# A change to a kernel

A Trainium2 kernel in raw Bass. Each change is traced through the code before it is run; then its result is given, and at the end why.

## The inputs

From the reference program:

~~~python
kernel_name = 'mk_seq_preln_d4_jaxref_r8_6b16f7'
~~~

The reference program's inputs, by name, type and shape:

~~~text
L0_attn_x: float32 [8, 512, 128]
L0_attn_Wq: float32 [128, 128]
L0_attn_Wk: float32 [128, 64]
L0_attn_Wv: float32 [128, 64]
L0_attn_memory: float32 [64, 64]
L0_attn_memory_norm: float32 [64]
L0_attn_memory_weight: float32 [1]
L0_ffn_gate_v: float32 [8, 128]
L0_ffn_gate_g: float32 [8]
L0_ffn_gate_b: float32 [8]
L0_ffn_w1_v: float32 [8, 512, 128]
L0_ffn_w1_g: float32 [8, 512]
L0_ffn_b1: float32 [8, 512]
L0_ffn_w2_v: float32 [8, 128, 512]
L0_ffn_w2_g: float32 [8, 128]
L0_ffn_b2: float32 [8, 128]
L1_attn_qK: float32 [128, 128]
L1_attn_qV: float32 [128, 128]
L1_attn_kK: float32 [128, 128]
L1_attn_kV: float32 [128, 128]
L1_attn_vK: float32 [128, 128]
L1_attn_vV: float32 [128, 128]
L1_attn_pK: float32 [128, 128]
L1_attn_pV: float32 [128, 128]
L1_attn_fK: float32 [512, 128]
L1_attn_fV: float32 [512, 128]
L1_ffn_Wg: float32 [128, 6]
L1_ffn_bg: float32 [6]
L1_ffn_W1: float32 [6, 128, 256]
L1_ffn_b1: float32 [6, 256]
L1_ffn_W2: float32 [6, 256, 128]
L1_ffn_b2: float32 [6, 128]
L2_attn_fw_in_w: float32 [512, 128]
L2_attn_fw_conv_w: float32 [256, 1, 4]
L2_attn_fw_conv_b: float32 [256]
L2_attn_fw_xproj_w: float32 [40, 256]
L2_attn_fw_dt_w: float32 [256, 8]
L2_attn_fw_dt_b: float32 [256]
L2_attn_fw_Alog: float32 [256, 16]
L2_attn_fw_Dp: float32 [256]
L2_attn_fw_out_w: float32 [128, 256]
L2_attn_bw_in_w: float32 [512, 128]
L2_attn_bw_conv_w: float32 [256, 1, 4]
L2_attn_bw_conv_b: float32 [256]
L2_attn_bw_xproj_w: float32 [40, 256]
L2_attn_bw_dt_w: float32 [256, 8]
L2_attn_bw_dt_b: float32 [256]
L2_attn_bw_Alog: float32 [256, 16]
L2_attn_bw_Dp: float32 [256]
L2_attn_bw_out_w: float32 [128, 256]
L2_attn_proj_w: float32 [128, 256]
L2_attn_proj_b: float32 [128]
L2_attn_ln_w: float32 [128]
L2_attn_ln_b: float32 [128]
L2_ffn_gate_W: float32 [128, 8]
L2_ffn_W1: float32 [8, 128, 64]
L2_ffn_b1: float32 [8, 64]
L2_ffn_W2: float32 [8, 64, 128]
L2_ffn_b2: float32 [8, 128]
L2_ffn_Ws1: float32 [128, 64]
L2_ffn_bs1: float32 [64]
L2_ffn_Ws2: float32 [64, 128]
L2_ffn_bs2: float32 [128]
L2_ffn_route_scale: float32 []
L3_attn_Wq: float32 [128, 128]
L3_attn_Wk: float32 [128, 128]
L3_attn_Wv: float32 [128, 128]
L3_ffn_gate_w: float32 [16, 128]
L3_ffn_expert_bias: float32 [16]
L3_ffn_w_gate: float32 [16, 128, 128]
L3_ffn_w_up: float32 [16, 128, 128]
L3_ffn_w_down: float32 [16, 128, 128]
L3_ffn_shared_gate_w: float32 [128, 128]
L3_ffn_shared_up_w: float32 [128, 128]
L3_ffn_shared_down_w: float32 [128, 128]
~~~

## The kernel

This version passes the check below. Parts that the changes do not touch are left out, as marked.

~~~python
from contextlib import ExitStack
import concourse.bass as bass
from concourse import mybir
F32 = mybir.dt.float32
BF16 = mybir.dt.bfloat16
ALU = mybir.AluOpType
ACT = mybir.ActivationFunctionType
AX = mybir.AxisListType
P = 128
NB = 8
L = 512
T = NB * L
# ... lines 13 to 23 left out
    def __init__(self, eng, sem, base=0):
        self.eng, self.sem, self.value = eng, sem, base
# ... lines 26 to 29 left out
def alone(eng, S):
    eng.sem_inc(S.passed, 1)
def stage_setup(nc, S, inp, fs):
    pending, clears = S.pending, S.clears
    S.pending, S.clears, S.n_cleared = [], [], len(clears)
# ... lines 35 to 73 left out
def layer_norm(nc, S, src, dst, aside=None, affine=None):
    call = S.ln_calls
    S.ln_calls += 1
    pending, clears, primes = S.pending, S.clears, S.primes
    S.pending, S.clears, S.primes = [], [], []
# ... lines 79 to 195 left out
    call = S.ln_calls
    S.ln_calls += 1
    pending, primes = S.pending, S.primes
    S.pending, S.primes = [], []
    clears, S.clears = S.clears, []
# ... lines 201 to 304 left out
def mixture(nc, S, f):
# ... lines 306 to 320 left out
    call = S.ln_calls
    S.ln_calls += 1
    pending, clears, primes = S.pending, S.clears, S.primes
    S.pending, S.clears, S.primes = [], [], []
# ... lines 325 to 328 left out
    with ExitStack() as ctx:
# ... lines 330 to 373 left out
        def _(pe):
# ... lines 375 to 430 left out
            for n in range(NB * U + LAG):
# ... lines 432 to 445 left out
                if n >= LAG:
# ... lines 447 to 449 left out
                    elif u == 0:
# ... lines 451 to 475 left out
        def _(act):
            def grade(n):
# ... lines 478 to 480 left out
                elif kind == "softmax":
# ... lines 482 to 521 left out
        def _(dve):
# ... lines 523 to 539 left out
            def rank_step(n, k):
                t = quarter(n)
                if k == 0:
# ... lines 543 to 545 left out
                    elif kind == "sigmoid_bias":
# ... lines 547 to 549 left out
                elif k <= E:
# ... lines 551 to 557 left out
                elif k == E + 1:
                    step(nc.vector.tensor_reduce(rank[:, t, :], beats[:, t, :, :], AX.X, ALU.add))
                elif k == E + 2:
                    target = gate[:, t, 0:E] if kind == "mask" else picked[:, t, :]
                    step(nc.vector.tensor_scalar(target, rank[:, t, :], float(K), None, ALU.is_lt))
                elif k <= E + 8:
# ... lines 564 to 568 left out
                    elif k == E + 4 and kind == "sigmoid":
                        step(nc.vector.tensor_scalar(picked[:, t, :], picked[:, t, :], f.route_scale, None, ALU.mult))
                    elif k == E + 5:
                        step(nc.vector.tensor_reduce(total[:, t], picked[:, t, :], AX.X, ALU.add))
                    elif k == E + 6:
                        step(nc.vector.reciprocal(total[:, t], total[:, t]))
                    elif k == E + 7:
                        step(nc.vector.tensor_tensor(gate[:, t, 0:E], picked[:, t, :], wide(total, t), ALU.mult))
                    elif k == E + 8 and f.factor != 1.0:
                        step(nc.vector.tensor_scalar(gate[:, t, 0:E], gate[:, t, 0:E], f.factor, None, ALU.mult))
                elif k == E + 9:
                    step(nc.vector.tensor_copy(parts[:, t, 0:EG], gate[:, t, :]))
                elif k == E + 10:
                    step(nc.vector.tensor_tensor(rest[:, t, :], gate[:, t, :], parts[:, t, 0:EG], ALU.subtract))
                elif k == E + 11:
                    step(nc.vector.tensor_copy(parts[:, t, SELW:SELW + EG], rest[:, t, :]))
                else:
                    nc.vector.tensor_tensor(parts[:, t, 2 * SELW:2 * SELW + EG], rest[:, t, :],
                                            parts[:, t, SELW:SELW + EG], ALU.subtract).then_inc(f.parts_done, 1)
            def scale(n):
                c, u = divmod(n, U)
                k = c * G + group_of[u]
                dve.wait_ge(f.spread_done, k + 1)
                if gated:
                    dve.wait_ge(f.multiplied, n + 1)
                else:
                    dve.wait_ge(f.activated, n + 1)
                if n >= R:
                    dve.wait_ge(f.used, n - R + 1)
                nc.vector.tensor_tensor(s[:, n % R, :], (m if gated else a)[:, n % R, :], spread[:, k % 2, :],
                                        ALU.mult).then_inc(f.scaled, 1)
                if u == 0 and c >= 1:
                    add(c - 1)
            def add(c):
                if f.b2 is not None:
                    dve.wait_ge(f.summed, c + 1)
                else:
                    dve.wait_ge(f.used, U * c + U)
                nc.vector.tensor_tensor(S.x[:, chunk(c)], S.x[:, chunk(c)], y[:, :], ALU.add).then_inc(f.added, 1)
            for sem, count in primes:
                dve.sem_inc(sem, count)
            for c in range(NB):
                dve.wait_ge(S.ln_mean, base + c + 1)
                nc.vector.tensor_tensor(h[:, chunk(c)], S.x[:, chunk(c)], ring[:, c % 4, :],
                                        ALU.subtract).then_inc(S.ln_centered, 1)
            dve.wait_ge(S.ln_std, call + 1)
            chain = Chain(dve, S.ln_step, 7 * call)
            nc.vector.tensor_scalar(v[:, :], var, EPS, None, ALU.add)
            chain(nc.vector.reciprocal(rstd[:, :], std[:, :]))
            chain(nc.vector.tensor_tensor(v[:, :], v[:, :], rstd[:, :], ALU.mult))
            chain(nc.vector.tensor_tensor(v[:, :], v[:, :], rstd[:, :], ALU.mult))
            chain(nc.vector.tensor_scalar(v[:, :], v[:, :], -0.5, 1.5, ALU.mult, ALU.add))
            chain(nc.vector.tensor_tensor(rstd[:, :], rstd[:, :], v[:, :], ALU.mult))
            chain(nc.vector.tensor_copy(root_parts[:, 0:NT], rstd[:, :]))
            chain(nc.vector.tensor_tensor(root_rest[:, :], rstd[:, :], root_parts[:, 0:NT], ALU.subtract))
            nc.vector.tensor_copy(root_parts[:, SELW:SELW + NT], root_rest[:, :]).then_inc(S.ln_split, 1)
            dve.wait_ge(S.ln_split, call + 1)
            nc.vector.tensor_tensor(root_parts[:, 2 * SELW:2 * SELW + NT], root_rest[:, :],
                                    root_parts[:, SELW:SELW + NT], ALU.subtract).then_inc(S.ln_rstd, 1)
            dve.wait_ge(S.ln_turned, call + 1)
            nc.vector.tensor_copy(root_rows[:, :], root_turned).then_inc(S.ln_rows, 1)
            for c in range(NB // 2):
                normalise(c)
            take_logits(0)
            for k in range(RANKS):
                rank_step(0, k)
            for c in range(NB // 2, NB):
                normalise(c)
            take_logits(1)
            for n in range(NB * U):
                if gated:
                    dve.wait_ge(f.activated, n + 1)
                    nc.vector.tensor_tensor(m[:, n % R, :], a[:, n % R, :], hid[:, 2 * (n % 2) + 1, :],
                                            ALU.mult).then_inc(f.multiplied, 1)
                    if n >= 1:
                        scale(n - 1)
                else:
                    scale(n)
                c, u = divmod(n, U)
                if c < 3:
                    for k in range(PER * u, min(PER * u + PER, RANKS)):
                        rank_step(c + 1, k)
            if gated:
                scale(NB * U - 1)
            add(NB - 1)
H, DH = 16, 8
ROWS = 9 * DH
MAX_AT = 96
MASKED = -1e30
TWO_ONES = 1.0019378662109375
BEHIND = 4
class Attention:
    pass
def new_attention(nc, S, name, KVH, causal):
    a = Attention()
    a.name, a.KVH, a.causal = name, KVH, causal
    a.scale = float(DH) ** -0.5
# ... lines 666 to 672 stand in the diff
    s, sem = State(), S.sem
    s.calls, s.causal = 0, 0
    s.stack = [[sem(f"at_stack{k}{g}") for g in range(4)] for k in range(2)]
    s.v_loaded = [sem("at_v0"), sem("at_v1")]
    s.ready = sem("at_ready")
    s.q_ready = sem("at_q_ready")
    s.k_ready = sem("at_k_ready")
    s.zeroed = sem("at_zeroed")
    s.ones = sem("at_ones")
    s.v_ready = sem("at_v_ready")
    s.scored = sem("at_scored")
    s.maxed = sem("at_maxed")
    s.max_turned = sem("at_max_turned")
# ... lines 686 to 692 stand in the diff
    s.pv_done = sem("at_pv_done")
    s.evacuated = sem("at_evacuated")
    s.pv_stored = [sem("at_pv_s0"), sem("at_pv_s1")]
    s.step = sem("at_step")
    S.at = s
    S.setup_primes += [(s.maxed, 3), (s.exp_done, 2), (s.pv_done, 2), (s.evacuated, 2)]
def attend(nc, S, a):
    s, KVH, HK = S.at, a.KVH, H // a.KVH
    call = s.calls
    s.calls += 1
    with ExitStack() as ctx:
        def sb(name, shape, dt=F32):
            return ctx.enter_context(nc.sbuf_tensor(f"{a.name}_{name}", shape, dt))
        def ps(name, shape):
            return ctx.enter_context(nc.psum_tensor(f"{a.name}_{name}", shape, F32))
        q = [sb(f"q{k}", [P, H, L], BF16) for k in range(2)]
        kk = [sb(f"k{k}", [P, KVH, L], BF16) for k in range(2)]
        v_in = [sb(f"v_in{k}", [P, TC, KVH * DH]) for k in range(2)]
        v = [sb(f"v{k}", [P, TC, KVH, 32]) for k in range(2)]
        prob = [sb(f"prob{k}", [P, 4, 2 * L]) for k in range(2)]
        top = sb("top", [P, TC, H])
        max_rest = sb("max_rest", [P, TC, 4])
        max_part = sb("max_part", [P, TC, 4, 4], BF16)
        max_row = [sb(f"max_row{k}", [16, L], BF16) for k in range(2)]
        pv_sb = [sb(f"pv_sb{k}", [P, L]) for k in range(2)]
        if a.causal:
            mask_q = sb("mask_q", [P, P], BF16)
            mask_k = sb("mask_k", [P, P], BF16)
        st = ps("st", [P, 2, 2 * L])
# ... lines 722 to 735 stand in the diff
        def steps(eng, body):
            body(0, True, False, 0)
            for b in range(1, NB):
                body(b, True, True, b % 2)
            body(NB, False, True, 0)
        def waves(b, A, B):
            for w in range(8):
                if w < BEHIND:
                    yield w, (b - 1 if B else None), w + 8 - BEHIND, 1
                else:
                    yield w, (b if A else None), w - BEHIND, 0
        nB = call * NB
        @block.sync
        def _(sp):
            def load(b, g, k, first=False):
                if first:
                    if k == 0:
                        sp.wait_ge(s.q_ready, 4 * call + g + 1)
                        sp.wait_ge(s.k_ready, 4 * call + g + 1)
                else:
                    sp.wait_ge(s.st_done, (nB + b - 2) * 32 + 8 * g + 8)
                alone(sp, S)
                n = 4 // HK
                for i in range(3):
                    r = 3 * DH * i
                    sp.dma_start(q[k][r:r + 3 * DH, 4 * g:4 * g + 4, :],
                                 a.q_rows[4 * g:4 * g + 4, :, chunk(b)].rearrange("h r n -> r h n")
                                 ).then_inc(s.stack[k][g], 16)
                    for j in range(3):
                        sp.dma_start(kk[k][r + DH * j:r + DH * j + DH, n * g:n * g + n, :],
                                     a.k_rows[n * g:n * g + n, DH * i:DH * i + DH, chunk(b)].rearrange("h r n -> r h n")
                                     ).then_inc(s.stack[k][g], 16)
            def store(b, g):
                sp.wait_ge(s.evacuated, (nB + b) * 4 + g + 3)
                alone(sp, S)
                sp.dma_start(a.pv[bass.ds(b, 1), g].rearrange("o p n -> (o p) n"),
                             pv_sb[g % 2][:, :]).then_inc(s.pv_stored[g % 2], 16)
            def load_v(b, k, first=False):
                if not first:
                    sp.wait_ge(s.v_ready, nB + b - 1)
                alone(sp, S)
                sp.dma_start(v_in[k][:, :, :], a.v[chunk(b), :].rearrange("(t p) c -> p t c", p=P)
                             ).then_inc(s.v_loaded[k], 16)
            def body(b, A, B, k):
                first = isinstance(b, int) and b == 0
                last = isinstance(b, int) and b == NB - 1
                if A and not last:
                    for g in range(2):
                        load(b + 1, g, 1 - k, first=first)
                    load_v(b + 1, 1 - k, first=first)
                for g in range(1, 4):
                    if B:
                        store(b - 1, g)
                    if A and not last and g < 3:
                        load(b + 1, g + 1, 1 - k, first=first)
                if A:
                    store(b, 0)
            for g in range(4):
                load(0, g, 0, first=True)
            load_v(0, 0, first=True)
            for r in (ROWS, ROWS + 28):
                sp.dma_start(q[1][r:r + 28, :, :], q[0][P - 28:P, :, :]).then_inc(s.zeroed, 16)
                sp.dma_start(kk[1][r:r + 28, :, :], kk[0][P - 28:P, :, :]).then_inc(s.zeroed, 16)
            sp.wait_ge(s.zeroed, 64 * call + 64)
            body(0, True, False, 0)
            for b in range(1, NB):
                body(b, True, True, b % 2)
            body(NB, False, True, 0)
            for k in range(2):
                sp.wait_ge(s.pv_stored[k], 16 * 2 * (nB + NB))
        @block.gpsimd
        def _(pool):
            for g in range(4):
                nc.gpsimd.memset(q[0][:, 4 * g:4 * g + 4, :].bitcast(F32), 0.0).then_inc(s.q_ready, 1)
                if a.causal and g == 0:
                    nc.gpsimd.memset(mask_q[:, :], 0.0).then_inc(s.step, 1)
                    nc.gpsimd.memset(mask_k[:, :], 0.0).then_inc(s.step, 1)
                    pool.wait_ge(s.step, 4 * s.causal + 2)
                    nc.gpsimd.affine_select(out=mask_q[:, :], in_=mask_q[:, :], compare_op=ALU.is_ge, fill=MASKED,
                                            base=0, pattern=[[-1, P]], channel_multiplier=1).then_inc(s.step, 1)
                    nc.gpsimd.affine_select(out=mask_k[:, :], in_=mask_k[:, :], compare_op=ALU.is_ge, fill=MASKED,
                                            base=0, pattern=[[1, P]], channel_multiplier=-1).then_inc(s.step, 1)
            nc.gpsimd.memset(max_part[:, :, :, :], 0.0).then_inc(s.max_step, 1)
            for k in range(2):
                nc.gpsimd.memset(v[k][:, :, :, :], 0.0).then_inc(s.ready, 1)
            pool.wait_ge(s.ready, 2 * call + 2)
            pool.wait_ge(s.max_step, 5 * 4 * nB + call + 1)
            for k in range(2):
                nc.gpsimd.memset(v[k][:, :, :, DH:DH + 1], 1.0).then_inc(s.ones, 1)
            pool.wait_ge(s.ones, 2 * call + 2)
            def split(b, g):
                most = top[:, :, 4 * g:4 * g + 4]
                pool.wait_ge(s.maxed, (nB + b) * 64 + 16 * g + 16 + 3)
                pool.wait_ge(s.max_turned, 4 * (nB + b) + g)
                alone(pool, S)
                chain = Chain(pool, s.max_step, 5 * (4 * (nB + b) + g) + call + 1)
                chain(nc.gpsimd.tensor_scalar(max_rest[:, :, :], most, -1.0, None, ALU.mult))
                alone(pool, S)
                chain(nc.gpsimd.tensor_copy(max_part[:, :, 0, :], max_rest[:, :, :]))
                alone(pool, S)
                chain(nc.gpsimd.tensor_tensor(max_rest[:, :, :], max_rest[:, :, :], max_part[:, :, 0, :], ALU.subtract))
                alone(pool, S)
                chain(nc.gpsimd.tensor_copy(max_part[:, :, 1, :], max_rest[:, :, :]))
                alone(pool, S)
                nc.gpsimd.tensor_tensor(max_part[:, :, 2, :], max_rest[:, :, :], max_part[:, :, 1, :], ALU.subtract
                                        ).then_inc(s.max_parts, 1)
                pool.sem_inc(s.max_step, 1)
            def body(b, A, B, k):
                if not A:
                    return
                pool.wait_ge(s.v_loaded[k], 16 * ((nB + b) // 2 + 1) if isinstance(b, int)
                             else 16 * (nB // 2) + 8 * (b - k) + 16)
                if not (isinstance(b, int) and b < 2):
                    pool.wait_ge(s.pv_done, (nB + b) * 8 - 6)
                alone(pool, S)
                nc.gpsimd.tensor_copy(v[k][:, :, :, 0:DH], v_in[k][:, :, :].rearrange("p t (h d) -> p t h d", d=DH)
                                      ).then_inc(s.v_ready, 1)
                for g in range(4):
# ... lines 854 to 864 stand in the diff
            if a.causal:
                pe.wait_ge(s.step, 4 * s.causal + 4)
            def bank_free(b, at, k):
                p = at - 3 if at != 2 else -4
                if p < 0:
                    pe.wait_ge(s.maxed, (nB + b) * 64 + TILE_AT[p + 69] - 64 + 1 + 3)
                elif p in TILE_AT:
                    pe.wait_ge(s.maxed, (nB + b) * 64 + TILE_AT[p] + 1 + 3)
                elif not (isinstance(b, int) and b == 0 and call == 0 and p == turn_slot(0)):
                    pe.wait_ge(s.max_copied, 4 * (nB + b) + p // 17)
            def score_tile(b, n, t, k):
                at = slot(4 * n + t)
                bank_free(b, at, k)
                if n % 4 == 0 and t == 0:
                    pe.wait_ge(s.stack[k][n // 4], 192 * ((nB + b) // 2 + 1) if isinstance(b, int)
                               else 96 * nB + 96 * (b - k) + 192)
                w = (t + 1) * P if a.causal else L
                last = nc.tensor.matmul(sc[:, at % 3, 0:w], q[k][0:MAX_AT, n, t * P:(t + 1) * P], kk[k][0:MAX_AT, n // HK, 0:w],
                                        start=True, stop=not a.causal)
                if a.causal:
                    last = nc.tensor.matmul(sc[:, at % 3, t * P:w], S.ident_b[:, :], mask_q[:, :], start=False, stop=True)
                last.then_inc(s.scored, 1)
            def scores_of_keys(bb, w, j, k):
# ... lines 888 to 895 stand in the diff
                    key = (2 * kp + kt) * P
                    last = nc.tensor.matmul(st[:, j % 2, col:col + wide], kk[k][:, n // HK, key:key + P],
                                            q[k][:, n, first:first + wide], start=True, stop=not a.causal)
                    if a.causal:
                        last = nc.tensor.matmul(st[:, j % 2, col:col + P], S.ident_b[:, :], mask_k[:, :],
                                                start=False, stop=True)
                last.then_inc(s.st_done, 1)
            def products(bb, w, k, kt):
                g, kp = w // 2, w % 2
                if kt == 0:
                    pe.wait_ge(s.exp_done, (nB + bb) * 32 + 4 * w + 4 + 2)
                    if kp == 0:
                        pe.wait_ge(s.evacuated, (nB + bb) * 4 + g + 2)
                    if w == 0:
                        pe.wait_ge(s.v_ready, nB + bb + 1)
                col, first, wide = SPAN[kp][kt]
                for j in range(4):
                    last = nc.tensor.matmul(pv[32 * j:32 * j + 32, first:L],
                                                v[k][:, 2 * kp + kt, (4 * g + j) // HK, :],
                                                prob[w % 2][:, j, col:col + wide], start=(kp == 0 and kt == 0),
                                                stop=(kp == 1 and kt == 1), tile_position=(0, 32 * j),
                                                skip_group_check=True)
                if kt == 1:
                    last.then_inc(s.pv_done, 1)
            def turn(b, g, at, reduced):
                pe.wait_ge(s.max_parts, 4 * (nB + b) + g + 1)
                pe.wait_ge(s.maxed, reduced)
                for t in range(TC):
                    last = nc.tensor.matmul(sc[0:16, at % 3, t * P:(t + 1) * P], max_part[:, t, :, :].rearrange("p i h -> p (i h)"),
                                            S.ident_b[:, :], start=True, stop=True)
                last.then_inc(s.max_turned, 1)
            def body(b, A, B, k):
                for w, bb, wb, odd in waves(b, A, B):
                    kb = k ^ odd
                    for j in range(4):
                        if bb is not None:
                            scores_of_keys(bb, wb, j, kb)
# ... lines 933 to 941 stand in the diff
                                turn(b - 1, 3, turn_slot(0), reduced)
                        if j % 2 == 1:
                            if w == BEHIND:
                                if B:
                                    products(b - 1, 7, k ^ 1, j // 2)
                            elif bb is not None:
                                products(bb, wb - 1, kb, j // 2)
            steps(pe, body)
        @block.scalar
        def _(act):
            def exps(bb, w):
                kp = w % 2
                act.wait_ge(s.pv_done, (nB + bb) * 8 + w + 1)
                for j in range(4):
                    act.wait_ge(s.st_done, (nB + bb) * 32 + 4 * w + j + 1)
                    nc.scalar.activation(prob[w % 2][:, j, 0:width(kp)], st[:, j % 2, 0:width(kp)], ACT.Exp,
                                         scale=a.scale).then_inc(s.exp_done, 1)
            def evacuate(bb, g):
                act.wait_ge(s.pv_done, (nB + bb) * 8 + 2 * g + 2 + 2)
                if not (isinstance(bb, int) and bb == 0 and call == 0 and g < 2):
                    act.wait_ge(s.pv_stored[g % 2], 32 * (nB + bb) + 16 * (g // 2))
                nc.scalar.activation(pv_sb[g % 2][:, :], pv[:, :], ACT.Copy).then_inc(s.evacuated, 1)
            def body(b, A, B, k):
                for w, bb, wb, odd in waves(b, A, B):
                    if bb is not None:
                        exps(bb, wb)
                        if wb % 2 == 0 and wb > 0:
                            evacuate(bb, wb // 2 - 1)
                    if w == BEHIND and B:
                        evacuate(b - 1, 3)
            steps(act, body)
        @block.vector
        def _(dve):
            for g in range(4):
                n = KVH // 4
# ... lines 977 to 984 stand in the diff
                    copy_rows(b - 1, 3)
                    return
                for n in range(H):
                    for t in range(TC):
                        w = (t + 1) * P if a.causal else L
# ... lines 990 to 1000 stand in the diff
def split3(chain, eng, src, rest, parts, between=lambda: None):
    chain(eng.tensor_copy(parts[:, 0, :], src))
    chain(eng.tensor_tensor(rest, src, parts[:, 0, :], ALU.subtract))
    between()
    chain(eng.tensor_copy(parts[:, 1, :], rest))
    return eng.tensor_tensor(parts[:, 2, :], rest, parts[:, 1, :], ALU.subtract)
def store_parts(sp, dst, c, parts, sem):
    for i in range(3):
        sp.dma_start(dst[:, DH * i:DH * i + DH, chunk(c)], parts[:, i, :]).then_inc(sem, 16)
STORES = 16 * 7
def projection_semaphores(S):
    s, sem = State(), S.sem
    s.calls, s.q_steps = 0, 0
    s.h_copied = sem("pj_h")
    s.projected = sem("pj_projected")
    s.copied = sem("pj_copied")
    s.q_parts, s.k_parts = sem("pj_q_parts"), sem("pj_k_parts")
    s.q_step, s.k_step = sem("pj_q_step"), sem("pj_k_step")
    s.stored = [sem("pj_stored0"), sem("pj_stored1")]
    S.pj = s
    S.setup_primes += [(s.copied, 3), (s.q_parts, 2), (s.k_parts, 2), (s.stored[0], STORES), (s.stored[1], STORES)]
def layer0_attention(nc, S, inp, f):
    a = new_attention(nc, S, "a0", 8, False)
    KV = a.KVH * DH
    with ExitStack() as ctx:
        def sb(name, shape, dt=F32):
            return ctx.enter_context(nc.sbuf_tensor(f"p0_{name}", shape, dt))
        w = State()
        w.loaded, w.count = S.sem("m0_loaded"), 16 * 8
        w.q, w.kv, w.mem, w.norm = sb("wq", [D, D]), sb("wkv", [D, 2 * KV]), sb("mem", [P, P]), sb("norm", [P, 2])
        S.clears += [w.mem, w.norm]
        S.pending += [(w.q[:, :], inp["L0_attn_Wq"], w.loaded), (w.kv[:, 0:KV], inp["L0_attn_Wk"], w.loaded),
                      (w.kv[:, KV:], inp["L0_attn_Wv"], w.loaded),
                      (S.w_mem[:, :], across(inp["L0_attn_memory_weight"], 1), w.loaded)]
        for g in range(2):
            S.pending += [(w.mem[KV * g:KV * g + KV, KV * g:KV * g + KV], inp["L0_attn_memory"], w.loaded),
                          (w.norm[KV * g:KV * g + KV, g:g + 1],
                           inp["L0_attn_memory_norm"].rearrange("(p o) -> p o", o=1), w.loaded)]
        layer_norm(nc, S, S.x, S.h)
        layer0_project(nc, S, a, w, f)
    attend(nc, S, a)
    combine(nc, S, a, S.x, S.w_dot[:, 0:1])
def layer0_project(nc, S, a, w, f):
    s, sem = S.pj, S.sem
    s.calls += 1
    KV = a.KVH * DH
    opened, expd, rounded, raised, k_rounded = (sem(f"m0_{n}") for n in ("opened", "exp", "q0", "high", "k0"))
    sigma, summed, inverted, widened, spread_inv, retrieved, num_copied, merged = (
        sem(f"m0_{n}") for n in ("sigma", "den", "inverted", "widened", "spread", "num", "num_copied", "merged"))
    step, k_step = sem("m0_step"), sem("m0_k_step")
    squared, counted, rooted, gained, listed, copied_out = (
        sem(f"m0_wn_{n}") for n in ("squared", "summed", "rooted", "gained", "diagonal", "spread"))
    E, HT = f.E, 4
    JOBS = 2 * E + 1
    jobs = ([f.w1[:, j * L:(j + 1) * L] for j in range(E)] + [f.w2[:, j * L:(j + 1) * L] for j in range(E)]
            + [f.router])
    def jobs_of(c):
        return range(min(3 * (c - 1), JOBS), min(3 * c, JOBS)) if c >= 1 else range(0)
    with ExitStack() as ctx:
        def sb(name, shape, dt=F32):
            return ctx.enter_context(nc.sbuf_tensor(f"p0_{name}", shape, dt))
        def ps(name, shape):
            return ctx.enter_context(nc.psum_tensor(f"p0_{name}", shape, F32))
        qf, kf = [sb(f"q{k}", [P, L]) for k in range(2)], [sb(f"k{k}", [KV, L]) for k in range(2)]
        vf = [sb(f"v{k}", [P, TC, KV]) for k in range(2)]
        qp, kp = [sb(f"qp{k}", [P, 3, L], BF16) for k in range(2)], [sb(f"kp{k}", [KV, 3, L], BF16) for k in range(2)]
        q_rest, k_rest = sb("q_rest", [P, L]), sb("k_rest", [KV, L])
        low = sb("low", [P, L])
        high, e = [sb(f"high{k}", [P, L]) for k in range(2)], [sb(f"e{k}", [P, L]) for k in range(2)]
        sg, inv, num_f = sb("sg", [P, L]), sb("inv", [P, L]), sb("num_f", [P, L])
        inv_t, inv_w = sb("inv_t", [P, TC, 2]), sb("inv_w", [P, TC, 2, KV])
        sq = [sb(f"sq{k}", [P, L]) for k in range(3)]
        diag = sb("diag", [P, E, P])
        qk_ps, v_ps = ps("qk_ps", [P, 2, L]), ps("v_ps", [P, TC, P])
        q_ps, k_ps = qk_ps[:, 0, :], qk_ps[:, 1, :]
        num, spread, den = ps("num", [P, L]), ps("spread", [P, L]), ps("den", [P, TC, 2])
        sums = ps("sums", [P, 48])
        gain_spread = qk_ps[:, :, :].rearrange("p b (e d) -> p (b e) d", d=D)
        block = ctx.enter_context(nc.Block())
        @block.sync
# ... lines 1081 to 1093 left out
        def _(pe):
# ... lines 1095 to 1122 left out
            def count_squares(n):
# ... lines 1124 to 1128 left out
                elif n < 2 * E:
# ... lines 1130 to 1274 left out
def combine(nc, S, a, dst, weight=None):
    sem, nm = S.sem, a.name
# ... lines 1277 to 1325 left out
    s, sem = State(), S.sem
# ... lines 1327 to 1337 left out
    S.pt = s
    S.setup_primes += [(s.expd, 2), (s.turned, 4), (s.taken, 2), (s.summed, 2), (s.merged, 1)]
def pattention(nc, S, name, src, keys, values, groups, a=None, merge=None):
    s, pj = S.pt, S.pj
    call = s.calls
    s.calls += 1
    nt = sum(groups)
    ng = len(groups)
    first = [sum(groups[:g]) for g in range(ng)]
# ... lines 1347 to 1351 left out
    with ExitStack() as ctx:
# ... lines 1353 to 1371 left out
        if a is not None:
            @block.sync
            def _(sp):
                with sp.Fori(0, NB // 2) as i:
                    for k in range(2):
                        c = 2 * i + k
                        sp.wait_ge(pj.copied, 3 * (pc + c) + 6)
                        alone(sp, S)
# ... lines 1380 to 1382 left out
                        alone(sp, S)
                        store_parts(sp, a.q_rows, c, qp[k], pj.stored[k])
                        sp.wait_ge(pj.k_parts, pc + c + 3)
                        alone(sp, S)
# ... lines 1387 to 1390 left out
        def _(pool):
            def copy_h(c):
                if c >= 2:
                    pool.wait_ge(s.scored, t0 + 4 * (c - 2) + 4)
                alone(pool, S)
                nc.gpsimd.tensor_copy(hc[c % 2][:, :], src[:, chunk(c)]).then_inc(s.h_copied, 1)
            def split_k(c):
# ... lines 1398 to 1400 left out
                alone(pool, S)
                chain = Chain(pool, pj.k_step, 3 * c)
                split3(chain, nc.gpsimd, kf[k][:, :], k_rest[:, :], kp[k],
                       lambda: alone(pool, S)).then_inc(pj.k_parts, 1)
# ... lines 1405 to 1459 left out
        def _(act):
            def take(c, n):
# ... lines 1462 to 1465 left out
                elif n == 1:
# ... lines 1467 to 1497 left out
        def _(dve):
# ... lines 1499 to 1516 left out
            def split_q(c, step):
# ... lines 1518 to 1526 left out
                elif step == 2:
# ... lines 1528 to 1560 left out
        S.pending = [(dst, src, s.loaded) for dst, src in loads] + S.pending
# ... lines 1562 to 1580 left out
def layer2_mamba(nc, S, inp):
    sem = S.sem
# ... lines 1583 to 1588 left out
    with ExitStack() as ctx:
# ... lines 1590 to 1644 left out
        with ExitStack() as inner:
# ... lines 1646 to 1661 left out
            bc_rows = nc.dram_tensor("a2_bc_rows", (2, 2 * STATES, L), F32).ap()
# ... lines 1663 to 1674 left out
            def wait(eng, s, value):
                if not isinstance(value, int) or value > 0:
# ... lines 1677 to 1731 left out
            def pe_unit(b, d, first, last_unit, ahead=True, projects=True):
                U = 2 * b + d
                nb, nd = (b, 1) if d == 0 else (b + 1, 0)
                for n in range(STATES):
# ... lines 1736 to 1745 left out
                    elif not first:
# ... lines 1747 to 2016 left out
        layer_norm(nc, S, S.h, S.h, affine=(small[:, 1:2], small[:, 2:3]))
def layer3_attention(nc, S, inp):
    sem = S.sem
    scale = float(D) ** -0.5
    with ExitStack() as ctx:
# ... lines 2022 to 2028 left out
        with ExitStack() as inner:
# ... lines 2030 to 2037 left out
            def _(pool):
                with pool.Fori(0, NB // 2) as i:
                    for k in range(2):
                        c = 2 * i + k
                        pool.wait_ge(projected, 3 * c + 3)
                        alone(pool, S)
# ... lines 2044 to 2162 left out
def new_mixture(S, name, kind, E, EG, K, func, units, factor=1.0, prep_steps=0):
    sem = S.sem
# ... lines 2165 to 2189 left out
def across(src, n, lo=0):
# ... lines 2191 to 2194 left out
def load_b2(S, f, b2, src, E, shared=None):
# ... lines 2196 to 2272 left out
    S = State()
# ... lines 2274 to 2276 left out
        def sem(name):
            handle = nc.alloc_semaphore(name=name)
            handles.append(handle)
            return handle
        handles = []
        S.sem = sem
        S.pending, S.clears, S.primes, S.setup_primes = [], [], [], []
        S.ln_calls = 0
        S.x = sb("x", [D, T])
        S.h = sb("h", [D, T])
        S.ones, S.mean_w, S.eps = sb("ones", [P, P]), sb("mean_w", [P, P]), sb("eps", [P, 1])
        S.ident, S.ident_b = sb("ident", [P, P]), sb("ident_b", [P, P], BF16)
        S.sel, S.sel_pair = sb("sel", [96, SELW, P], BF16), sb("sel_pair", [96, 4, P], BF16)
        S.x_loaded, S.setup_step, S.cleared = sem("x_loaded"), sem("setup_step"), sem("cleared")
        S.stored, S.passed = sem("stored"), sem("passed")
        S.ln_mean, S.ln_centered, S.ln_squared, S.ln_var = (sem(f"ln_{n}") for n in ("mean", "centered", "squared", "var"))
        S.ln_std, S.ln_rstd, S.ln_rows, S.ln_spread = (sem(f"ln_{n}") for n in ("std", "rstd", "rows", "spread"))
        S.ln_normed, S.ln_step, S.ln_turned, S.ln_split = (sem(f"ln_{n}") for n in ("normed", "step", "turned", "split"))
# ... lines 2295 to 2302 left out
        S.w_mem, S.w_dot = sb("w_mem", [P, 1]), sb("w_dot", [P, 1])
# ... lines 2304 to 2392 left out
def kernel(**inputs):
# ... lines 2394 to 2400 left out
    for name, a in laid.items():
        arrays[f"in_{name}"] = a
        aps[name] = nc.dram_tensor(f"in_{name}", a.shape, _mybir.dt.from_np(a.dtype), kind="ExternalInput").ap()
    out = nc.dram_tensor("out_xT", (D, T), F32, kind="ExternalOutput").ap()
# ... lines 2405 to 2407 left out
~~~

## The check

Each version is built for the chip and then run in the instruction-level simulator with its race detector on. The run must end, and the outputs must be finite and agree with the reference within bounds. A version can fail by a data race, a semaphore race, a deadlock, NaN or inf, wrong values, a read of memory that it has not written, or a refusal by the build. The simulator fills memory that was never written with NaN and refuses most reads of bytes that still belong to an earlier tile. The race detector takes semaphore waits and drains, with what follows from them, as order. Queue order serves between TensorE's matmuls and transposes, except in the row-tile case below; on another engine it does not order a compute instruction's write after an earlier compute instruction's read, whatever the distance. It also counts as data races, when nothing orders them, two engines on one PSUM bank and 32-partition quadrant, reads included; two matmuls from different row tiles of one tiling mode into one bank and quadrant; and two Pool instructions in which different Q7 cores both read or both write the same 16 partitions, the cores being counted from each operand's start partition. A wait on an engine's compute instruction covers its earlier compute instructions. Most reads of SBUF or PSUM bytes last written under another tensor's name are refused, padding included.

## Change 1, to the kernel above

~~~diff
--- before.py
+++ after.py
@@ -666,7 +666,6 @@
     a.q_rows = nc.dram_tensor(f"{name}_q_rows", (H, 3 * DH, T), BF16).ap()
     a.k_rows = nc.dram_tensor(f"{name}_k_rows", (KVH, 3 * DH, T), BF16).ap()
     a.v = nc.dram_tensor(f"{name}_v_rows", (T, KVH * DH), F32).ap()
-    a.max_rows = nc.dram_tensor(f"{name}_max_rows", (2, 4, 12, L), BF16).ap()
     a.pv = nc.dram_tensor(f"{name}_pv_rows", (NB, 4, P, L), F32).ap()
     return a
 def attention_semaphores(S):
@@ -686,7 +685,6 @@
     s.max_parts = sem("at_max_parts")
     s.max_copied = sem("at_max_copied")
     s.max_step = sem("at_max_step")
-    s.max_stored = sem("at_max_stored")
     s.max_loaded = [sem("at_max_l0"), sem("at_max_l1")]
     s.st_done = sem("at_st_done")
     s.exp_done = sem("at_exp_done")
@@ -722,14 +720,15 @@
         sc = ps("sc", [P, 3, L])
         pv = ps("pv", [P, L])
         block = ctx.enter_context(nc.Block())
+        TURN_AFTER = 4 if a.causal else 6
         if a.causal:
             SPAN = [[(0, 0, L), (L, P, L - P)], [(0, 2 * P, 2 * P), (2 * P, 3 * P, P)]]
         else:
             SPAN = [[(0, 0, L), (L, 0, L)]] * 2
         def slot(i):
-            return i + sum(1 for h in range(4) if i >= 16 * h + 4)
+            return i + sum(1 for h in range(4) if i >= 16 * h + TURN_AFTER)
         def turn_slot(h):
-            return 17 * h + 4
+            return 17 * h + TURN_AFTER
         TILE_AT = {slot(i): i for i in range(64)}
         def width(kp):
             return sum(w for _, _, w in SPAN[kp])
@@ -854,11 +853,10 @@
                     split(b, g)
                     pool.wait_ge(s.max_copied, 4 * (nB + b) + g + 1)
                     alone(pool, S)
-                    nc.gpsimd.dma_start(a.max_rows[k, g], max_row[g % 2][0:12, :]).then_inc(s.max_stored, 16)
-                    pool.wait_ge(s.max_stored, 64 * (nB + b) + 16 * g + 16)
-                    alone(pool, S)
-                    nc.gpsimd.dma_start(q[k][MAX_AT:MAX_AT + 3, 4 * g:4 * g + 4, :].rearrange("r h n -> r (h n)"),
-                                        a.max_rows[k, g].rearrange("(i h) n -> i (h n)", i=3)).then_inc(s.max_loaded[k], 16)
+                    for i in range(3):
+                        nc.gpsimd.dma_start(q[k][MAX_AT + i:MAX_AT + i + 1, 4 * g:4 * g + 4, :]
+                                            .rearrange("r h n -> (r h) n"), max_row[g % 2][4 * i:4 * i + 4, :]
+                                            ).then_inc(s.max_loaded[k], 16)
             steps(pool, body)
         @block.tensor
         def _(pe):
@@ -888,8 +886,7 @@
                 g, kp = w // 2, w % 2
                 n = 4 * g + j
                 if kp == 0 and j == 0:
-                    pe.wait_ge(s.max_loaded[k], 64 * ((nB + bb) // 2) + 16 * g + 16 if isinstance(bb, int)
-                               else 32 * nB + 32 * (bb - k) + 16 * g + 16)
+                    pe.wait_ge(s.max_loaded[k], 192 * ((nB + bb) // 2) + 48 * g + 48)
                 pe.wait_ge(s.exp_done, (nB + bb) * 32 + 4 * w + j + 1)
                 for kt in range(2):
                     col, first, wide = SPAN[kp][kt]
@@ -933,9 +930,9 @@
                         if A:
                             score_tile(b, 2 * w + j // 2, 2 * j % 4, k)
                             score_tile(b, 2 * w + j // 2, 2 * j % 4 + 1, k)
-                        if j == 1 and w % 2 == 0:
+                        if 2 * j + 2 == TURN_AFTER and w % 2 == 0:
                             h = w // 2
-                            reduced = (nB + b) * 64 + (16 * h + 1 + 1 if A else 0) + 3
+                            reduced = (nB + b) * 64 + (16 * h + TURN_AFTER - 3 + 1 if A else 0) + 3
                             if h > 0 and A:
                                 turn(b, h - 1, turn_slot(h), reduced)
                             elif h == 0 and B:
@@ -977,8 +974,9 @@
                 nc.vector.memset(kk[0][64:P, n * g:n * g + n, :].bitcast(F32), TWO_ONES).then_inc(s.k_ready, 1)
             def copy_rows(b, g):
                 dve.wait_ge(s.max_turned, 4 * (nB + b) + g + 1)
-                if not (isinstance(b, int) and b == 0 and call == 0 and g < 2):
-                    dve.wait_ge(s.max_stored, 16 * (4 * (nB + b) + g - 1))
+                n = 4 * (nB + b) + g - 2
+                if n >= 0:
+                    dve.wait_ge(s.max_loaded[n // 4 % 2], 192 * (n // 8) + 48 * (n % 4) + 48)
                 nc.vector.tensor_copy(max_row[g % 2][:, :], sc[0:16, turn_slot((g + 1) % 4) % 3, :]).then_inc(s.max_copied, 1)
             def body(b, A, B, k):
                 if not A:
@@ -990,11 +988,11 @@
                         dve.wait_ge(s.scored, (nB + b) * 64 + 4 * n + t + 1)
                         nc.vector.tensor_reduce(top[:, t, n:n + 1], sc[:, slot(4 * n + t) % 3, 0:w], AX.X, ALU.max
                                                 ).then_inc(s.maxed, 1)
-                    if n % 4 == 0:
-                        if n > 0:
-                            copy_rows(b, n // 4 - 1)
-                        elif B:
-                            copy_rows(b - 1, 3)
+                        if 4 * (n % 4) + t + 1 == TURN_AFTER:
+                            if n >= 4:
+                                copy_rows(b, n // 4 - 1)
+                            elif B:
+                                copy_rows(b - 1, 3)
             steps(dve, body)
     if a.causal:
         s.causal += 1
~~~

### Trace

1. Hunks in order.
 - `max_rows` DRAM tensor and semaphore `max_stored` go.
 - `TURN_AFTER` (4 causal, 6 otherwise) replaces 4 in `slot` and `turn_slot`, so the `sc` bank of each non-causal turn moves.
 - Pool: the DRAM bounce becomes three SBUF-to-SBUF DMAs per group from `max_row[g % 2]` to `q[k]` partitions 96..98, 16 each on `max_loaded[k]`. One wait and one `alone` go.
 - PE `scores_of_keys` waits 192 per batch pair plus 48 per group.
 - PE issues the turn after j with `2 * j + 2 == TURN_AFTER`, with a new `reduced`.
 - DVE `copy_rows` waits on `max_loaded` of two groups earlier.
 - DVE copies after the tile counted by `TURN_AFTER`, inside the t loop.

2. Slots, non-causal. Tiles 0..5 take slots 0..5, the turn takes 6, and tile 6 takes 7. Turns sit at 6, 23, 40, 57, and the last tiles 61, 62, 63 at 65, 66, 67. The special cases at=0,1,2 map to p+69 = 66, 67, 65, all in `TILE_AT`, with banks 0, 1, 2 matching. `p // 17` gives 0, 1, 2, 3 for the turn slots. The causal numbers are the old ones.

3. Does PE reach the turn at the right tile? Per w, 8 tiles are issued, and after j there are 8w+2j+2. At even w, j=2 gives 16h+6, and j=1 gives 16h+4. Both equal the first tile after `turn_slot(h)`.

4. Is the bank of the turn free? Slot 6 reuses bank 0 from slot 3, tile 3, whose reduction count is 4 plus 3 primes. `reduced` is 16h + 6 - 3 + 1 + 3 = 16h + 7, the same. For h=3, slot 57 follows slot 54, tile 51: count 52, and 48+4 = 52. Causal: 16h+2, as before. At b=NB, `reduced` covers every tile.

5. Who guards the skipped turn in batch 0 of call 0? Slot 9 has p=6 and takes no wait. Its bank was last read by the reduction of tile 3. The preceding slot 8 waits p=5, tile 5, whose reduction is later on DVE, so its completion covers tile 3. In call 1 the `max_copied` wait is already met, and the same cover applies.

6. DVE side. `4 * (n % 4) + t + 1 == 6` holds at n%4=1, t=1. n=1 copies (b-1, 3), n=5 copies (b, 0), n=13 copies (b, 2), each after 16h+6 tiles. The causal case is n%4=0, t=3. The copy reads `turn_slot((g + 1) % 4) % 3`: for g=0, slot 23, bank 2, where PE turned. Slot 26 then waits `max_copied` 4(nB+b)+1, the count of that copy.

7. Deadlock? Slot 9 of batch b needs the copy of (b-1, 3). DVE reaches it after tile 5, which is issued. The turn needs `max_parts` from Pool, which needs tiles of b-1 reduced, the preceding turn and, ahead of these in Pool's order, the copy of the preceding group. The copy needs a load two groups old. PE at w=2 j=0 waits for the load of group 3, whose turn was at w=0, j=2. The chain moves forward. For b=NB the turn is still at w=0 and `copy_rows(b - 1, 3)` runs.

8. Counts. Three DMAs give 48 per group and 192 per batch of one parity. nB = 8·call is even, so (nB+bb)//2 earlier batches used `max_loaded[k]`. Batch 0, g=0: 48. Batch 3, g=2, call 0: 192+96+48 = 336. Batch 7, g=3: 576+192 = 768 = 4·192. DVE: n=0 waits sem 0 at 48; n=13 is batch 3, group 1, parity 1: 192+48+48 = 288, right. Call 1, b=0, g=0: n=30, batch 7, group 2, 576+96+48 = 720, right.

9. Can increments of the next group meet a wait for an earlier one? DMAs of several groups share one semaphore, and the Trainium skill's page on DMA warns that early engine increments of a later DMA can fill the count. PE waits for load g=0 at w=4 j=0, while turn(b, 1) is issued at w=4 j=1 or 2. It waits for load 1 at w=6 j=0 before turn 2, for load 2 at the next w=0 j=0 before turn 3, and for load 3 at w=2 j=0 before the next group 0. The DMA of group n+1 needs `max_copied`, hence its turn, hence that full wait. One group is in flight at a time. The three DMAs within a group are waited on only by their total.

10. The removed `max_stored` wait held Pool until the DRAM rows landed. No DRAM row is read now. It also guarded `max_row` reuse. The new DVE wait covers n-2, and `max_turned` already implies loads up to n-1 landed. Source data: `pool.wait_ge(s.max_copied, ...)` stays before the DMAs. At the end, PE waits for group 3 of batch 7, so no DMA outlives the call unobserved.

11. Does the write of `q[k]` rows 96..98 meet an old reader? Batch b-2 was read by `scores_of_keys` well before turn(b, g) on PE, and Pool waits for the copy after that turn. `score_tile` reads only rows 0..95. The zeroing writes to `q[1]` are awaited by SP before the later stack loads, on which batch 1's scores depend. `sc`'s other readers keep their waits.

12. Layout. `max_part` is viewed as "p (i h)", so row 4i+h of `max_row` is part i of head 4g+h. The new DMA sends rows 4i..4i+3 to partition 96+i, heads 4g..4g+3: the same mapping as before. Both sides are [4, 512] BF16, with no cast.

13. Is the destination view legal? `.rearrange("r h n -> (r h) n")` merges a one-partition dim with h: row 8192 elements, count 1, and h step 512, count 4. If it keeps the flat meaning, offsets stay inside partition 96+i. The skill's DMA page says the DGE takes the partition from dim 0, and warns of later dims that step partitions. Here it is the reverse, a leading dim that steps within one. Whether the size-1 partition dim is kept when this is lowered is not shown, and the skill does not state a refusal of this form for DMA. It stays a risk without a proven fault.

14. Weighing. Slots, counts, waits and mapping all agree in both modes. The riskiest access is the single-partition destination view. As to order, the shared `max_loaded` is closed by `pe.wait_ge(s.max_loaded[k], 192 * ((nB + bb) // 2) + 48 * g + 48)` ahead of the next turn. The forecast is a pass, with refusal or mis-addressing of that view as the residue.

Verdict before the run: it passes the check (chance of passing: 76 in 100).

### Result

The version was refused by the build.

~~~text
AssertionError: Cannot rearrange SBTensorHandle or PSumTensorHandle across different partitions
  line 805, in attend: @block.gpsimd
  line 860, in _: steps(pool, body)
  line 736, in steps: body(0, True, False, 0)
  line 858, in body: .rearrange("r h n -> (r h) n"), max_row[g % 2][4 * i:4 * i + 4, :]
~~~

## Trying a fix

The message refuses the view at line 858 while body(0, True, False, 0) is built: `.rearrange("r h n -> (r h) n")` on `q[k]`. Step 13 weighed this view but left it unproven. The dim r is the partition dim; the change merges it with h, which steps inside the partition, and one partition in r does not exempt it. The old view merged only h and n. The repair must keep the partition dim alone on both sides while one head's row moves from source partition 4i+h to partition 96+i. One DMA per part and head does so without any regrouping: 3 x 4 DMAs of [1, 512]. A group then adds 12 x 16 = 192 and a batch 768, so both waits on `max_loaded` must follow.

~~~diff
--- before.py
+++ after.py
@@ -855,7 +855,8 @@
                     alone(pool, S)
                     for i in range(3):
-                        nc.gpsimd.dma_start(q[k][MAX_AT + i:MAX_AT + i + 1, 4 * g:4 * g + 4, :]
-                                            .rearrange("r h n -> (r h) n"), max_row[g % 2][4 * i:4 * i + 4, :]
-                                            ).then_inc(s.max_loaded[k], 16)
+                        for h in range(4):
+                            nc.gpsimd.dma_start(q[k][MAX_AT + i:MAX_AT + i + 1, 4 * g + h, :],
+                                                max_row[g % 2][4 * i + h:4 * i + h + 1, :]
+                                                ).then_inc(s.max_loaded[k], 16)
             steps(pool, body)
         @block.tensor
@@ -887,5 +888,5 @@
                 n = 4 * g + j
                 if kp == 0 and j == 0:
-                    pe.wait_ge(s.max_loaded[k], 192 * ((nB + bb) // 2) + 48 * g + 48)
+                    pe.wait_ge(s.max_loaded[k], 768 * ((nB + bb) // 2) + 192 * g + 192)
                 pe.wait_ge(s.exp_done, (nB + bb) * 32 + 4 * w + j + 1)
                 for kt in range(2):
@@ -977,5 +978,5 @@
                 n = 4 * (nB + b) + g - 2
                 if n >= 0:
-                    dve.wait_ge(s.max_loaded[n // 4 % 2], 192 * (n // 8) + 48 * (n % 4) + 48)
+                    dve.wait_ge(s.max_loaded[n // 4 % 2], 768 * (n // 8) + 192 * (n % 4) + 192)
                 nc.vector.tensor_copy(max_row[g % 2][:, :], sc[0:16, turn_slot((g + 1) % 4) % 3, :]).then_inc(s.max_copied, 1)
             def body(b, A, B, k):
~~~

Each side of every DMA is now a plain slice of one partition and 512 elements, so nothing is regrouped across partitions. The mapping of row 4i+h to part i, head 4g+h stays. Both waits ask for whole groups, and PE still waits for one group before the turn that leads to the next. The residue is the fourfold number of DMAs and the larger counts, up to 3072 per call and parity, or a second fault in the moved turns. Chance of passing: 83 in 100.

The patched version passed the check.

The patched version passed the check, so the one-head slices, the 12 DMAs per group and both new wait counts hold together there; it was not run on a chip. The patch cures the fault for the check: the direct SBUF-to-SBUF transfer and the moved turns stay, and no order is added. It gives up the three-DMA form, since each part now goes out as four DMAs.

## Why change 1 failed

The rule comes from the builder's message: a view of an `SBTensorHandle` or `PSumTensorHandle` may not be regrouped across its partition dim. A likely reason why a slice with `r` of size 1 is refused too is that the builder goes by the dims merged and not by their sizes; the message does not show its test. Before the change, the SBUF side kept `r` alone, and the 12 rows were regrouped in the DRAM tensor `max_rows` through `"(i h) n -> i (h n)"`.

On a chip. The build refuses this version, so no program exists and nothing reaches a chip.

The trace in hindsight. Step 13 went wrong. It asked of the right view "Is the destination view legal?", then rested on "offsets stay inside partition 96+i" and left the form as "a risk without a proven fault". It reasoned from the descriptor rule of the DMA page instead of from what the builder accepts. Step 14 named the view as the riskiest access but weighed it as a residue.

The printed code gave a strong hint. The replaced line kept `r` first on SBUF, and the views of `gain_spread` and `v_in[k]` keep `p`. Merges or splits of a leading dim, such as `"(i h) n -> i (h n)"` and `"o p n -> (o p) n"`, appear on DRAM tensors. The bounce through `a.max_rows` served that regrouping.

The slot and bank numbers in steps 2 to 6 hold on recount, and the patched version passed with them. The counts of step 8 hold for three DMAs per group, a form that was not run; the patched version has four times as many DMAs and scales both waits to match. The row mapping of step 12 is kept.

To carry over. Check every new `rearrange` of an SBUF or PSUM tensor for what it does to dim 0, above all where a change replaces a DRAM bounce by an SBUF-to-SBUF DMA: here the builder refused a pattern that merges dim 0 with another dim, though the slice held one partition.
